# A change to a kernel

A Trainium2 kernel in raw Bass. Each change is traced through the code before it is run; then its result is given, and at the end why.

## The inputs

The reference program's inputs, by name, type and shape:

~~~text
x: float32 [32, 64, 256]
ctx_2048: float32 [32, 64, 256]
L0_attn_w_q: float32 [256, 2048]
L0_attn_b_q: float32 [2048]
L0_attn_w_k: float32 [256, 2048]
L0_attn_b_k: float32 [2048]
L0_attn_w_v: float32 [256, 2048]
L0_attn_b_v: float32 [2048]
L0_attn_w_o: float32 [2048, 256]
L0_attn_b_o: float32 [256]
L0_xattn_w: float32 [256]
L0_xattn_u: float32 [256]
L0_ffn_gate_w: float32 [16, 256]
L0_ffn_expert_up_w: float32 [16, 352, 256]
L0_ffn_expert_down_w: float32 [16, 256, 176]
L0_ffn_shared_up_w: float32 [704, 256]
L0_ffn_shared_down_w: float32 [256, 352]
L1_attn_Wq: float32 [256, 256]
L1_attn_Wk: float32 [256, 256]
L1_attn_Wv: float32 [256, 256]
L1_attn_Wout: float32 [256, 256]
L1_attn_lambda_q1: float32 [8]
L1_attn_lambda_k1: float32 [8]
L1_attn_lambda_q2: float32 [8]
L1_attn_lambda_k2: float32 [8]
L1_attn_rms_weight: float32 [16]
L1_xattn_decay: float32 []
L1_xattn_W_in: float32 [256, 256]
L1_xattn_b_in: float32 [256]
L1_xattn_W_out: float32 [256, 256]
L1_xattn_b_out: float32 [256]
L1_xattn_gamma: float32 [256]
L1_xattn_beta: float32 [256]
L1_ffn_weight: float32 [256, 256]
L1_ffn_rram_variation: float32 [256, 256]
~~~

## The kernel

This version passes the check below. Parts that the changes do not touch are left out, as marked.

~~~python
import math
import numpy as np
import concourse.bass as bass
from concourse import mybir
from contextlib import ExitStack
BATCH, SEQ, DIM = 32, 64, 256
P = 128
KC = DIM // P
TOK = 256
NBLK = BATCH * SEQ // TOK
TC = TOK // P
BB = TOK // SEQ
# ... lines 13 to 15 left out
NGRP = H0 // GH
SCALE0 = float(D0) ** -0.5
LN_EPS = 1e-5
SEQ1 = SEQ + 1
NSEQ = KC * BB
NEXP, IEXP = 16, 176
TOPK = 4
ROWS_X = BATCH * SEQ + P
XW = DIM + 16
LAST = NBLK - 1
HALF = IEXP // 2
NCH = BATCH * SEQ // P
NSH = 2 * NCH
# ... lines 29 to 35 stand in the diff
VW = 2 * D1 + 1
USUB = 8
NUNIT = SUB // USUB * TC
LAMBDA_INIT = 0.8 - 0.6 * float(np.exp(-0.3 * 12))
SCALE1 = float(D1) ** -0.5
RMS_SCALE = 0.125
SUM_LIMIT = 2.0 ** 128 * RMS_SCALE ** 2
ABS_LIMIT = 1.01 * SUM_LIMIT ** 0.5 / RMS_SCALE
TH_X, SC_X = 0.33, 0.5
TH_W, SC_W = 0.2, 0.6
class Chain:
    def __init__(self, eng, sem, block, per_block, first=0):
        self.eng, self.sem, self.per, self.n = eng, sem, per_block, 0
        self.base = first + block * per_block
# ... lines 50 to 58 left out
def wait(eng, sem, count):
    if isinstance(count, int) and count <= 0:
        return
    eng.wait_ge(sem, count)
def memory(nc, st):
    f32, f32r, bf16, i32 = mybir.dt.float32, mybir.dt.float32r, mybir.dt.bfloat16, mybir.dt.int32
    T = {}
# ... lines 66 to 84 left out
    R0 = place(N0, ("xn", [P, TC, DIM]), ("x1", [P, TC, DIM]), ("xg", [P, 2, TC, XW]),
# ... lines 86 to 89 left out
    end = place(G0, ("stat", [P, TC, 6]), ("mv", [P, TC, 2]), ("rstd", [P, TC]), ("half", [P, TC]),
# ... lines 91 to 94 left out
                ("csum", [P, NSEQ]), ("zero", [P, XW]), ("gate_w", [P, KC, NEXP]),
# ... lines 96 to 98 left out
                ("gmask", [P, TC, 4]), ("epad", [P, TC, 24]), ("erep", [P, TC, 24]),
                ("etop", [P, TC, 8]), ("esel", [P, TC, 8]), ("cw", [P, TC, NEXP]),
                ("chosen", [P, TC, NEXP]), ("chosen16", [P, TC, NEXP], bf16),
                ("rowid", [P, TC, NEXP]), ("rtop", [P, TC, 8]), ("same", [P, TC, TOPK, NEXP]),
                ("ident_r", [P, P], f32r), ("slot", [P, NCH, TOPK], i32), ("share", [P, NCH, TOPK]), ("tab", [P, 2], i32), ("ids", [P, NCH], i32), ("fill_i", [P, NEXP], i32),
                ("tab_f", [P, 82]), ("cnt_i", [P, NEXP], i32), ("jcol", [P, 1]))
    assert end <= nc.sbuf_usable_end, (end, nc.sbuf_usable_end)
    up0 = place(W0, ("sh_hi", [P, 2, KC, 2 * IEXP], f32r), ("sh_lo", [P, 2, KC, 2 * IEXP], f32r),
                ("sh_dn", [HALF, 2, 2, DIM]))
    end = place(up0, ("up_hi", [P, NEXP, KC, 2 * IEXP], f32r), ("up_lo", [P, NEXP, KC, 2 * IEXP], f32r),
                ("down", [HALF, NEXP, 2, DIM]))
    assert end <= Q0
    end = place(Q0, ("e_stage", [P, NSTG_E, KC * 2 * IEXP]))
# ... lines 112 to 118 stand in the diff
    place(I0, ("mask1", [P, USUB * SEQ], bf16))
    end = place(W0, ("x3", [P, 5, TC, DIM]))
    assert end <= up0
    end = place(up0, ("x4", [P, 2, TC, DIM]), ("n1", [P, TC, DIM]), ("att", [P, TC, DIM]),
                ("xt1", [P, KC, TOK]), ("att_t", [P, KC, TOK]), ("bc", [P, TC, DIM]), ("ob", [P, TC, DIM]),
                ("rp", [P, TC, 2 * DIM]), ("rq", [P, 2 * DIM]), ("zn", [P, TC, DIM]), ("hi_q", [P, TC, DIM]), ("xa", [P, TC, DIM]),
                ("xq", [P, TC, DIM], bf16), ("xq_t", [P, KC, TOK], bf16), ("k_bd", [P, 2, USUB, SEQ]),
                ("ex", [P, 2, USUB, SEQ]), ("et", [P, 2, 4 * P]),
                ("yg", [P, 2, 2, TC, DIM]), ("v_bd", [P, 2, TC, 2, H1, 2 * VW]),
                ("osc", [P, TC, SUB * 16]), ("d", [P, TC, DIM]), ("sq", [P, TC * DIM]))
    assert end <= Q0
    end = place(N0, ("sum_w0", [P, KC, DIM]), ("sum_w1", [P, KC, DIM]), ("wq_a", [P, KC, DIM]),
                ("wq_b", [P, KC, DIM]), ("wq_r", [P, KC, DIM]))
# ... lines 132 to 143 left out
    T["banks"] = [st.enter_context(nc.psum_tensor(f"bank{n}", [P, 512], f32)) for n in range(8)]
    return T
def attention_and_wkv(nc, T, sem, x, ctx_ch, w_qkv, w_o, b_qkv, b_o, wkv_wu, ident_h, mask_h,
                      decay_h, gate_h, tri_h, base_h, jcol_h, ids_h, blank_h,
                      x_mid, ctx_sum, ctx_total, xn_t, xs, yt, y3, x_sh):
# ... lines 149 to 151 left out
    mid_blk = x_mid.rearrange("(i c p) d -> i p c d", c=TC, p=P)
# ... lines 153 to 155 left out
    (w_hi, w_lo, wo_hi, wo_lo, v, qk, shifted, probs, pt, at_hi, at_lo, xt_hi, xt_lo, xin, xres,
     mask16, bo_row, b_col, xn, x1, xg, xgt, terms, kch, decay, top, vch, ident, ident16) = (
        T[n] for n in """w_hi w_lo wo_hi wo_lo v qk shifted probs pt at_hi at_lo xt_hi xt_lo xin
        xres mask16 bo_row b_col xn x1 xg xgt terms kch decay top vch ident ident16""".split())
    (stat, mv, rstd, half, kstat, kmv, krstd, gstat, gmv, grstd, rowmax, rowsum, rowinv, wu, keep,
     time_w, total_w, csum, zero) = (
        T[n] for n in """stat mv rstd half kstat kmv krstd gstat gmv grstd rowmax rowsum rowinv wu
        keep time_w total_w csum zero""".split())
    (gate_w, tri16, base0, base, lg, r2, gpad, grep, gtop, gsel, gmask, epad, erep, etop, esel, cw,
     chosen, chosen16, rowid, rtop, same, slot, share, tab, tab_f, cnt_i, jcol, ids, fill_i) = (
        T[n] for n in """gate_w tri16 base0 base lg r2 gpad grep gtop gsel gmask epad erep etop esel
        cw chosen chosen16 rowid rtop same slot share tab tab_f cnt_i jcol ids fill_i""".split())
    expd = shifted
    E2V, E2, EV, E, A, A2 = range(6)
# ... lines 170 to 220 left out
    k_chain = sem("k_chain")
    kt_done = sem("kt_done")
    k_copied = sem("k_copied")
    wkv_chain = sem("wkv_chain")
    args_ready = sem("args_ready")
    wexp_done = sem("wexp_done")
    y_ready = sem("y_ready")
    keep_exp = sem("keep_exp")
    time_chain = sem("time_chain")
    c_weighed = sem("c_weighed")
    c_summed = sem("c_summed")
    d_csum = sem("d_csum")
    d_total = sem("d_total")
# ... lines 234 to 240 stand in the diff
    g_rs = sem("g_rs")
    g_norm = sem("g_norm")
    g_chain = sem("g_chain")
    g_tr_done = sem("g_tr_done")
    g_copied = sem("g_copied")
    gate_done = sem("gate_done")
    gate_read = sem("gate_read")
    g_exp_done = sem("g_exp_done")
    chosen_ready = sem("chosen_ready")
    rank_done = sem("rank_done")
    slots_ready = sem("slots_ready")
    tab_ready = sem("tab_ready")
    share_ready = sem("share_ready")
# ... lines 254 to 256 left out
    x2_ready = sem("x2_ready")
# ... lines 258 to 270 left out
    def sync(sp):
# ... lines 272 to 288 left out
        def body(i, last):
            wait(sp, x1_ready, i)
            sp.dma_start(xres[:, :, :], x_blk[i]).then_inc(d_res, 16)
            if not last:
# ... lines 293 to 299 left out
        def wkv_store(i):
            sp.wait_ge(x2_ready, i + 1)
# ... lines 302 to 304 left out
        for dst, src in ((gate_w, gate_h), (tri16, tri_h), (base0, base_h), (jcol, jcol_h),
                         (ids, ids_h), (zero, blank_h)):
# ... lines 307 to 311 left out
        sp.dma_start(xs[1 + NEXP * ROWS_X:1 + NEXP * ROWS_X + P, :], zero[:, :]).then_inc(d_zero, 16)
# ... lines 313 to 319 left out
        wkv_store(0)
        for i in range(2, NBLK):
# ... lines 322 to 324 left out
            wkv_store(i - 1)
        wkv_load(LAST)
        return {"tokens_store": tokens_store, "wkv_store": wkv_store}
    def gpsimd(pool):
        pool.memset(probs[:, :, :], 0.0).then_inc(s_set, 1)
        pool.memset(half[:, :], -0.5).then_inc(s_set, 1)
        pool.memset(xg[:, :, :, :], 0.0).then_inc(s_set, 1)
# ... lines 332 to 350 left out
        def residual(i):
            pool.wait_ge(d_res, 16 * (i + 1))
            pool.tensor_tensor(xres[:, :, :], xres[:, :, :],
                               bo_row[:, :].unsqueeze(1).broadcast_to([P, TC, DIM]),
                               ALU.add).then_inc(res_ready, 1)
        def weigh(i):
            pool.wait_ge(args_ready, i + 1)
            pool.wait_ge(d_ctx, 16 * (i + 1))
            pool.tensor_tensor(top[:, :, 0:SEQ], vch[:, :, :],
                               time_w[:, :].unsqueeze(1).broadcast_to([P, NSEQ, SEQ]),
                               ALU.mult).then_inc(c_weighed, 1)
            pool.wait_ge(c_weighed, i + 1)
            ch = Chain(pool, c_chain, i, HALVINGS - 1)
            for n in range(1, HALVINGS):
                h = SEQ >> n
                ch(pool.tensor_tensor(top[:, :, 0:h], top[:, :, 0:h], top[:, :, h:2 * h], ALU.add))
            ch.end()
            wait(pool, d_csum, 16 * i)
            pool.tensor_tensor(csum[:, :].unsqueeze(2), top[:, :, 0:1], top[:, :, 1:2], ALU.add
                               ).then_inc(c_summed, 1)
# ... lines 371 to 395 stand in the diff
            if not last:
                norm_rstd(i + 1)
            residual(i)
            for j in range(NGRP):
# ... lines 400 to 414 stand in the diff
        pool.wait_ge(d_const, 16 * 5)
        scale_probs(0)
        body(0, True, False)
        body(1, False, False)
        for i in range(2, NBLK):
            body(i, False, i == LAST)
        return {"k_rstd": k_rstd, "weigh": weigh, "g_rstd": g_rstd, "scatter": scatter}
    def tensor(pe):
        def x_transpose(i):
            pe.wait_ge(ln_done, i + 1)
            wait(pe, k_copied, i - 1)
            for c in range(TC):
                for k in range(KC):
# ... lines 428 to 496 left out
                    mm = split3(p_out[:, c, :], at_hi[:, a, e, cols], at_lo[:, a, e, cols],
                                wo_hi[:, h, :], wo_lo[:, h, :],
                                h == 0 and c == 0, h == H0 - 1)
            mm.then_inc(wo_done, 1)
        def ch_transpose(dst_sem, src):
            for c in range(TC):
                for k in range(KC):
                    mm = nc.tensor.transpose(p_misc[:, k * TOK + c * P:k * TOK + c * P + P],
                                             src[:, c, k * P:k * P + P], ident[:, :])
            mm.then_inc(dst_sem, 1)
        def k_transpose(i, x_done):
            pe.wait_ge(k_norm, i + 1)
            pe.wait_ge(x_split, x_done)
            wait(pe, x2_ready, i)
            wait(pe, gate_read, i)
            ch_transpose(kt_done, xk)
        def y_transpose(i, x_done):
            pe.wait_ge(y_ready, i + 1)
            pe.wait_ge(x_split, x_done)
            wait(pe, slots_ready, i)
            for c in range(TC):
                for k in range(KC):
                    mm = nc.tensor.matmul(p_misc[:, c * DIM + k * P:c * DIM + k * P + P],
                                          y_ch[:, k * TOK + c * P:k * TOK + c * P + P],
                                          ident[:, :], start=True, stop=True, is_transpose=True)
            mm.then_inc(yt_done, 1)
        def g_transpose(b):
            pe.wait_ge(g_norm, b + 1)
            pe.wait_ge(x2_ready, b + 1)
            for c in range(TC):
                for k in range(KC):
                    mm = nc.tensor.transpose(p_misc[:, k * TOK + c * P:k * TOK + c * P + P],
                                             xg[:, b % 2, c, k * P:k * P + P], ident[:, :])
            mm.then_inc(g_tr_done, 1)
        def gate(b):
            if b == 0:
# ... lines 533 to 541 left out
        def rank(b, x_done):
            pe.wait_ge(chosen_ready, b + 1)
            pe.wait_ge(x_split, x_done)
# ... lines 545 to 551 left out
        def slot_(i, j, first, last):
            m = NGRP * i + j
            nxt = (j + 2) % NGRP
            more = not (last and j >= 2)
            transpose_probs(m)
            if more:
                if nxt == 0:
                    pe.wait_ge(x_split, i + 2)
                if first and j < 2:
# ... lines 561 to 565 left out
            if not (last and j == NGRP - 1):
                scores(m + 1, (j + 1) % 2)
            if j == 1 and not last:
                x_transpose(i + 1)
            mix_values(m, 0, j % 2)
            if j == 2 and i >= 2:
                rank(i - 2, i + 1 if last else i + 2)
            if more:
                project_qk(m + 2, nxt, 2)
            if j == 0 and i >= 2:
                gate(i - 2)
            if more:
                project_qk(m + 2, nxt, 3)
            if j == 0 and not first:
                k_transpose(i - 1, i + 1)
            if first:
                pe.wait_ge(w_lo_done, OUT_AT[j])
            project_out(m, i, j, 0)
            mix_values(m, 1, j % 2)
            if more:
                if first and j < 2:
                    pe.wait_ge(w_lo_done, QKV_AT[nxt])
                project_v(m + 2, nxt, 0)
                project_v(m + 2, nxt, 1)
            if j == 3 and not first:
                y_transpose(i - 1, i + 1 if last else i + 2)
            project_out(m, i, j, 1)
        def body(i, first, last):
            for j in range(NGRP):
                slot_(i, j, first, last)
        pe.wait_ge(d_ident, 16)
        x_transpose(0)
        pe.wait_ge(x_split, 1)
        for g in range(2):
            pe.wait_ge(w_lo_done, QK_AT[g])
            for hh in range(GH):
                project_qk(g, g, hh)
            pe.wait_ge(w_lo_done, QKV_AT[g])
            for c in range(TC):
                project_v(g, g, c)
            if g == 0:
                pe.wait_ge(s_const16, 1)
# ... lines 608 to 613 left out
        return {"g_transpose": g_transpose, "gate": gate, "rank": rank, "k_transpose": k_transpose,
                "y_transpose": y_transpose}
    def scalar(act):
# ... lines 617 to 659 left out
        def g_copy(b):
# ... lines 661 to 667 left out
        def body(i, first, last):
            for j in range(NGRP):
                m = NGRP * i + j
                nxt = (j + 2) % NGRP
                more = not (last and j >= 2)
# ... lines 673 to 675 left out
                if j == 0 and i >= 2:
                    g_copy(i - 2)
# ... lines 678 to 680 left out
                if not (last and j == NGRP - 1):
# ... lines 682 to 686 left out
                if j == 0 and not first:
                    wkv_k(i - 1)
                attn_hi(m, j, 1)
                if first and j < NGRP - 1:
                    for n in range(SPLIT[j], SPLIT[j + 1]):
                        weights_hi(n)
                if j == 1 and not first:
                    wkv_exp(i - 1)
                if j == 1 and not last:
# ... lines 696 to 714 left out
        for rows in (yt, y3):
            act.dma_start(rows.rearrange("(p r) d -> p r d", p=P),
                          zero[:, 0:DIM].unsqueeze(1).broadcast_to([P, ROWS_X // P, DIM])
                          ).then_inc(d_zero, 16)
        act.dma_start(x_sh[0:P, :], zero[:, 0:DIM]).then_inc(d_zero, 16)
# ... lines 720 to 722 left out
        return {"g_copy": g_copy, "g_exp": g_exp, "wkv_k": wkv_k, "wkv_exp": wkv_exp}
    def vector(dve):
# ... lines 725 to 805 left out
        def k_apply(i, x_done):
            dve.wait_ge(krs, i + 1)
            dve.wait_ge(xt_done, x_done)
# ... lines 809 to 816 left out
        def wkv_args(i):
# ... lines 818 to 840 left out
        def wkv_scan(i):
# ... lines 842 to 853 left out
        def wkv_mix(i):
# ... lines 855 to 862 left out
        def wkv_y(i):
# ... lines 864 to 883 left out
        def wkv_add(i):
            dve.wait_ge(yt_done, i + 1)
            nc.vector.tensor_tensor(x1[:, :, :], x1[:, :, :],
                                    p_misc[:, :].rearrange("p (c d) -> p c d", c=TC),
                                    ALU.add).then_inc(x2_ready, 1)
        G_STEPS = 29
        chains = {}
        def g_stats(b):
            dve.wait_ge(x2_ready, b + 1)
            wait(dve, g_norm, b)
            chains["g"] = ch = Chain(dve, g_chain, b, G_STEPS)
            ch.also(nc.vector.bn_stats(gstat[:, 0, :], x1[:, 0, :]))
            ch(nc.vector.bn_stats(gstat[:, 1, :], x1[:, 1, :]))
            nc.vector.nop(nofuse=True)
            ch.also(nc.vector.bn_aggr(gmv[:, 0, :], gstat[:, 0, :]))
            ch(nc.vector.bn_aggr(gmv[:, 1, :], gstat[:, 1, :]))
            nc.vector.tensor_scalar(gmv[:, :, 1], gmv[:, :, 1], LN_EPS, None, ALU.add
# ... lines 901 to 907 stand in the diff
            ins.then_inc(g_norm, 1)
        def g_soft(b):
            ch = Chain(dve, g_chain, b, G_STEPS)
            ch.n = 4
            dve.wait_ge(gate_done, b + 1)
            logits = p_misc[:, 0:TC * NEXP].rearrange("p (c e) -> p c e", c=TC)
            ch(nc.vector.tensor_reduce(r2[:, 0, :], logits, AX.X, ALU.max))
            nc.vector.tensor_tensor(lg[:, :, :], logits,
                                    r2[:, 0, :].unsqueeze(2).broadcast_to([P, TC, NEXP]),
                                    ALU.subtract).then_inc(gate_read, 1)
        def g_top(b):
            ch = Chain(dve, g_chain, b, G_STEPS)
# ... lines 920 to 963 left out
        def g_slots(b):
# ... lines 965 to 979 left out
            nc.vector.tensor_copy(slot[:, TC * b:TC * b + TC, :], rtop[:, :, 0:TOPK]
                                  ).then_inc(slots_ready, 1)
            assert ch.n == 27
        def g_share(b):
            ch = Chain(dve, g_chain, b, G_STEPS)
            ch.n = 27
            full = [P, TC, TOPK, NEXP]
            ch(nc.vector.tensor_tensor(same[:, :, :, :], rowid[:, :, :].unsqueeze(2).broadcast_to(full),
                                       rtop[:, :, 0:TOPK].unsqueeze(3).broadcast_to(full),
# ... lines 989 to 994 left out
        def tables():
# ... lines 996 to 998 left out
            dve.wait_ge(slots_ready, NBLK)
# ... lines 1000 to 1014 left out
            ch(nc.vector.scalar_tensor_tensor(t_of, e_of, float(ROWS_X), t_of, ALU.mult, ALU.add))
            nc.vector.tensor_copy(fill_i[:, :], base[:, :]).then_inc(tab_ready, 1)
            nc.vector.tensor_scalar(tab[:, 0:1], t_of, float(1 + NEXP * ROWS_X), None, ALU.min
                                    ).then_inc(tab_ready, 1)
            nc.vector.tensor_scalar(tab[:, 1:2], e_of, float(NEXP - 1), None, ALU.min
                                    ).then_inc(tab_ready, 1)
# ... lines 1021 to 1031 left out
        def body(i, first, last):
            for j in range(NGRP):
                m = NGRP * i + j
                more = not (last and j >= 2)
                copy_pt(m, 0)
                copy_pt(m, 1)
                if j == 0:
                    if not first:
                        k_stats(i - 1)
                        k_apply(i - 1, i + 1)
                if not (last and j == NGRP - 1):
                    shift(m + 1)
                attn_lo(m, j, 0)
                if j == 0 and i >= 2:
                    g_soft(i - 2)
# ... lines 1047 to 1049 left out
                if j == 0 and not last:
                    norm_stats(i + 1)
                    norm_apply(i + 1, i)
                if j == 1 and not first:
                    wkv_args(i - 1)
                if not (last and j == NGRP - 1):
                    sums(m + 1)
                if j == 3 and not first:
                    wkv_y(i - 1)
                if j == 2 and not first:
                    wkv_scan(i - 1)
# ... lines 1061 to 1064 left out
                if first and j < NGRP - 1:
                    for n in range(SPLIT[j], SPLIT[j + 1]):
                        weights_lo(n)
                if j == 2 and not first:
                    wkv_mix(i - 1)
                if j == 1 and not last:
                    x_lo(i + 1)
                if j == 1 and i >= 2:
                    g_top(i - 2)
                if j == 3 and not first:
                    wkv_add(i - 1)
                    g_stats(i - 1)
                    g_apply(i - 1)
                if first and j == NGRP - 1:
# ... lines 1079 to 1096 left out
        for n in range(QKV_AT[1] + 3, QKV_AT[2]):
            weights_lo(n)
        body(0, True, False)
        body(1, False, False)
        for i in range(2, NBLK):
            body(i, False, i == LAST)
        return {"k_stats": k_stats, "k_apply": k_apply, "wkv_args": wkv_args, "wkv_scan": wkv_scan,
                "wkv_mix": wkv_mix, "wkv_y": wkv_y, "wkv_add": wkv_add, "g_stats": g_stats,
                "g_apply": g_apply, "g_soft": g_soft, "g_top": g_top, "g_slots": g_slots,
                "g_share": g_share, "tables": tables}
    seen = dict(d_tok=d_tok, d_mid=d_mid, d_scat=d_scat, tab_ready=tab_ready, wo_done=wo_done,
                k_copied=k_copied, d_csum=d_csum, d_total=d_total, yt_done=yt_done,
                scores_done=scores_done, share_ready=share_ready, c_summed=c_summed,
                w_hi_done=w_hi_done, w_lo_done=w_lo_done, ln_chain=ln_chain, k_chain=k_chain,
                sm_chain=sm_chain, time_chain=time_chain, s_set=s_set, keep_exp=keep_exp,
                d_const=d_const, ln_var=ln_var, kvar=kvar, g_var=g_var, ln_rstd=ln_rstd, krs=krs,
                g_rs=g_rs, d_zero=d_zero)
    return {"sync": sync, "gpsimd": gpsimd, "tensor": tensor, "scalar": scalar, "vector": vector}, seen
def experts(nc, T, sem, A, xn_t, x_mid, xs, yt, y3, x_sh, w_up, w_down):
    f32, f32r = mybir.dt.float32, mybir.dt.float32r
    ALU, ACT = mybir.AluOpType, mybir.ActivationFunctionType
    (sh_hi, sh_lo, sh_dn, up_hi, up_lo, down, e_stage, xe, et_hi, et_lo, act_e, act_t, y_sb, x2e, ident,
     tab, fill_i, zero) = (T[n] for n in """sh_hi sh_lo sh_dn up_hi up_lo down e_stage xe et_hi et_lo act_e act_t y_sb
     x2e ident tab fill_i zero""".split())
    bank = T["banks"]
    p_gu = bank[0:2]
    p_y, p_xt, p_at = bank[2], bank[3], bank[4]
# ... lines 1124 to 1131 stand in the diff
    et_done = sem("et_done")
    et_hi_done = sem("et_hi_done")
    et_split = sem("et_split")
    up_done = sem("up_done")
    tanh_done = sem("tanh_done")
    lift_done = sem("lift_done")
    act_ready = sem("act_ready")
    at_done = sem("at_done")
    at_copied = sem("at_copied")
    low_done = sem("low_done")
    sh_ready = sem("sh_ready")
    y_out = sem("y_out")
    gone = dict(d_y=d_y, d_sh=d_sh, y_out=y_out)
    def source(s):
        return s // 2 if s < NSH else NCH + s - NSH
    def expert_slot(w):
        return (sh_hi[:, w], sh_lo[:, w]) if w < 2 else (up_hi[:, w - 2], up_lo[:, w - 2])
    def outputs_read(s):
        return s // 2 if s < NSH else NCH + s - NSH
    def sync(sp, tail):
        def weights(w):
            if w >= NSTG_E:
                sp.wait_ge(up_lo_done, A_PIECES + w - NSTG_E + 1)
            e = w - 2
            sp.dma_start(e_stage[:, w % NSTG_E, :], w_up[:, e]).then_inc(d_w[w % NSTG_E], 16)
            sp.dma_start(down[:, e], w_down[:, e]).then_inc(d_w[w % NSTG_E], 16)
        def stage(w):
            sp.dma_start(e_stage[:, w, :], w_up[:, w + NEXP]).then_inc(d_w[w], 16)
        def lower(w):
            sp.dma_start(sh_dn[:, w], w_down[:, w + NEXP]).then_inc(d_w[w], 16)
        def tokens(ch):
            b, c = ch // TC, ch % TC
            sp.wait_ge(A["d_tok"], 16 * (b + 1))
            wait(sp, et_split, ch - NDE + 1)
            sp.dma_start(xe[:, ch % NXE, 0:DIM].rearrange("p (k t) -> p k t", k=KC),
                         xn_t[b].rearrange("p (k t) -> p k t", k=KC)[:, :, c * P:c * P + P]
                         ).then_inc(d_e[ch % NDE], 16)
        def rows(r):
            q = NCH + r
            wait(sp, et_split, q - NDE + 1)
# ... lines 1172 to 1192 stand in the diff
        sp.wait_ge(A["wo_done"], 2 * NGRP * NBLK)
        tokens(0)
# ... lines 1195 to 1202 stand in the diff
        tokens(3)
        for s in range(NSTEP + 4):
# ... lines 1205 to 1217 stand in the diff
                if ch + 4 < NCH:
# ... lines 1219 to 1227 stand in the diff
                rows(1)
                rows(2)
            if s >= NSH:
                r = s - NSH
                if r + 3 < NTILE:
                    rows(r + 3)
                tail["constants"](r)
    def tensor(pe, tail):
        experts_of = {}
        def split3(out, l_hi, l_lo, r_hi, r_lo, start, stop):
            nc.tensor.matmul(out, l_hi, r_hi, start=start, stop=False, skip_group_check=True)
            nc.tensor.matmul(out, l_hi, r_lo, start=False, stop=False, skip_group_check=True)
            return nc.tensor.matmul(out, l_lo, r_hi, start=False, stop=stop, skip_group_check=True)
        def turn(q):
            pe.wait_ge(d_e[q % NDE], 16 * (q // NDE + 1))
            wait(pe, et_split, q)
            for k in range(KC):
                mm = nc.tensor.transpose(p_xt[:, k * P:k * P + P], xe[:, q % NXE, k * P:k * P + P],
                                         ident[:, :])
            mm.then_inc(et_done, 1)
        def up(s):
# ... lines 1249 to 1255 left out
            else:
# ... lines 1257 to 1259 left out
                if r == 0:
                    pe.wait_ge(A["tab_ready"], 3)
                e = experts_of[r] = pe.value_load(tab[r:r + 1, 1:2], min_val=0, max_val=NEXP - 1)
                w_hi, w_lo = (t[:, bass.ds(e, 1)].rearrange("p a k d -> p (a k) d") for t in (up_hi, up_lo))
# ... lines 1264 to 1275 left out
        def low(s):
            pe.wait_ge(at_copied, s + 1)
            if s < NSH:
                first, last = s % 2 == 0, s % 2 == 1
                if first:
                    wait(pe, sh_ready, s // 2)
                w = sh_dn[:, s % 2]
            else:
                first = last = True
                pe.wait_ge(sh_ready, NCH)
                wait(pe, y_out, s - NSH)
                w = down[:, bass.ds(experts_of[s - NSH], 1)].rearrange("p a h d -> p (a h) d")
            for h in range(2):
                mm = nc.tensor.matmul(p_y[:, 0:DIM], act_t[:, s % 2, h * P:h * P + P], w[:, h, :],
                                      start=first and h == 0, stop=last and h == 1)
            mm.then_inc(low_done, 1)
        tail["g_transpose"](LAST - 1)
        tail["gate"](LAST - 1)
        tail["k_transpose"](LAST, NBLK)
        for s in range(NSTEP + 2):
            if s == NSH:
                turn_act(NSH - 1)
                low(NSH - 2)
                low(NSH - 1)
                turn(source(NSH))
                turn(source(NSH + 1))
            if s < NSTEP:
                up(s)
            if NSH + 2 <= s + 2 < NSTEP:
                turn(source(s + 2))
            if 1 <= s < NSTEP + 1 and s != NSH:
                turn_act(s - 1)
            if s >= 2 and s not in (NSH, NSH + 1):
# ... lines 1309 to 1322 stand in the diff
        def weights_hi(w):
            act.wait_ge(d_w[w % NSTG_E], 32 * (w // NSTG_E + 1))
            nc.scalar.activation(expert_slot(w)[0].rearrange("p k d -> p (k d)"),
                                 e_stage[:, w % NSTG_E, :], ACT.Copy).then_inc(up_hi_done, 1)
        def x_hi(q):
            if q < NCH:
                act.wait_ge(d_e[q % NDE], 16 * (q // NDE + 1))
                src = xe[:, q % NXE, 0:DIM]
                wait(act, up_done, 2 * (q - 1))
            else:
                act.wait_ge(et_done, q - NCH + 1)
                src = p_xt[:, 0:KC * P]
                act.wait_ge(up_done, 2 * min(q - 1, NCH) + max(q - 1 - NCH, 0))
            nc.scalar.activation(et_hi[:, q % 2, :], src, ACT.Copy).then_inc(et_hi_done, 1)
        def tanh(s):
            act.wait_ge(up_done, s + 1)
            wait(act, at_done, s - 1)
            nc.scalar.activation(act_e[:, s % 2, :], p_gu[s % 2][:, 0:IEXP], ACT.Tanh, scale=0.5
                                 ).then_inc(tanh_done, 1)
        def at_copy(s):
# ... lines 1343 to 1348 stand in the diff
        weights_hi(0)
        x_hi(0)
        weights_hi(1)
        for s in range(NSTEP + 1):
            if s == NSH:
                at_copy(NSH - 1)
                x_hi(source(NSH))
                x_hi(source(NSH + 1))
            if s < NSTEP:
                tanh(s)
            if s + 2 < NSTEP and (s >= NSH or s + 2 < NSH and s % 2 == 0):
                x_hi(source(s + 2))
            if s >= 1 and s != NSH:
# ... lines 1362 to 1373 stand in the diff
            dve.wait_ge(up_hi_done, A_PIECES + w + 1)
            hi, lo = expert_slot(w)
            nc.vector.tensor_tensor(lo.rearrange("p k d -> p (k d)"), e_stage[:, w % NSTG_E, :],
                                    hi.rearrange("p k d -> p (k d)").bitcast(f32), ALU.subtract
                                    ).then_inc(up_lo_done, 1)
        def x_lo(q):
            dve.wait_ge(et_hi_done, q + 1)
            src = xe[:, q % NXE, 0:DIM] if q < NCH else p_xt[:, 0:KC * P]
            nc.vector.tensor_tensor(et_lo[:, q % 2, :], src, et_hi[:, q % 2, :].bitcast(f32),
                                    ALU.subtract).then_inc(et_split, 1)
        def lift(s):
            dve.wait_ge(tanh_done, s + 1)
            a, gu = act_e[:, s % 2, :], p_gu[s % 2]
            nc.vector.scalar_tensor_tensor(a, a, 1.0, gu[:, 0:IEXP], ALU.add, ALU.mult
                                           ).then_inc(lift_done, 1)
            dve.wait_ge(lift_done, s + 1)
            nc.vector.tensor_tensor(a, gu[:, IEXP:2 * IEXP], a, ALU.mult).then_inc(act_ready, 1)
        def take(s):
# ... lines 1392 to 1399 stand in the diff
                dve.wait_ge(low_done, s + 1)
                wait(dve, d_y[(r - NYS) % NTAB], 16 * ((r - NYS) // NTAB + 1))
                nc.vector.tensor_scalar(y_sb[:, r % NYS, :], p_y[:, 0:DIM],
                                        xe[:, (NCH + r) % NXE, DIM + 1:DIM + 2], None, ALU.mult
                                        ).then_inc(y_out, 1)
        tail["k_stats"](LAST)
        tail["g_soft"](LAST - 1)
        tail["k_apply"](LAST, NBLK)
        weights_lo(0)
        x_lo(0)
        weights_lo(1)
        for s in range(NSTEP + 2):
            if s == NSH:
                take(NSH - 1)
                x_lo(source(NSH))
                x_lo(source(NSH + 1))
            if s < NSTEP:
                lift(s)
            if s + 2 < NSTEP and (s >= NSH or s + 2 < NSH and s % 2 == 0):
                x_lo(source(s + 2))
            if s < NSH and s % 2 == 0:
# ... lines 1421 to 1448 stand in the diff
            tail["constants"](s - NSH)
    def gpsimd(pool, tail):
        tail["k_rstd"](LAST)
        for n in range(2, 4):
            tail["scatter"](LAST - 2, n)
        tail["weigh"](LAST)
        for n in range(4, 8):
            tail["scatter"](LAST - 2, n)
        for n in range(3):
            tail["scatter"](LAST - 1, n)
        tail["g_rstd"](LAST)
        for n in range(3, 8):
            tail["scatter"](LAST - 1, n)
        for n in range(8):
            tail["scatter"](LAST, n)
        tail["constants"]()
        def store(r):
# ... lines 1466 to 1473 stand in the diff
                out_offset=bass.IndirectOffsetOnAxis(
                    ap=xe[:, (NCH + r) % NXE, DIM:DIM + 1].bitcast(mybir.dt.int32), axis=0),
                in_=y_sb[:, r % NYS, :], in_offset=None, compute_op=ALU.add).then_inc(d_y[r % NTAB], 16)
        for r in range(NTILE):
            store(r)
    return {"sync": sync, "gpsimd": gpsimd, "tensor": tensor, "scalar": scalar, "vector": vector}, gone
def layer1(nc, T, sem, A, E, ctx_sum, ctx_total, summary, x_sh, yt, y3, w_in, b_in, w_out, b_out, w_qk, w_v,
           w_wo, lambdas, rms_col, gamma, beta, w_ffn, rope_h, bd_mask_h, circ_h, mask_h, out):
    f32, bf16 = mybir.dt.float32, mybir.dt.bfloat16
    ALU, ACT, AX = mybir.AluOpType, mybir.ActivationFunctionType, mybir.AxisListType
    sh_blk = x_sh[P:, :].rearrange("(i c p) d -> i p c d", c=TC, p=P)
    out_blk = out.rearrange("(i c p) d -> i p c d", c=TC, p=P)
# ... lines 1486 to 1509 left out
    RSTD = {1: (A["ln_rstd"], NBLK), 2: (A["krs"], NBLK), 3: (A["g_rs"], NBLK), 4: (S["lnr4"], 0)}
# ... lines 1511 to 1514 left out
    PA, PB = {}, {}
# ... lines 1516 to 1703 left out
    def tensor(pe):
        def tenant(which, name, b):
            done, read, at = (("a_done", "a_read", PA[name, b]) if which == "a"
                              else ("b_done", "b_read", PB[name, b]))
            wait(pe, S[read], at)
            return S[done]
# ... lines 1710 to 1715 left out
        def t1(b):
            pe.wait_ge(S["n1_ready"], b + 1)
            done = tenant("a", "t1", b)
            turn(p_a, n1).then_inc(done, 1)
        def val(b):
            done = tenant("b", "val", b)
# ... lines 1722 to 1725 left out
            mm.then_inc(done, 1)
        def qk(b, c):
            done = tenant("a", f"qk{c}", b)
# ... lines 1729 to 1731 left out
            mm.then_inc(done, 1)
        def turn_qk(b, c):
            pe.wait_ge(S["rp_ready"], TC * b + c + 1)
            done = tenant("a", f"turn{c}", b)
            for n in range(4):
                mm = nc.tensor.transpose(p_a[:, n * P:n * P + P], rp[:, c, n * P:n * P + P], ident[:, :])
            mm.then_inc(done, 1)
# ... lines 1739 to 1778 left out
        def mix(b):
            pe.wait_ge(S["d_ready"], 4 * (b + 1))
            done = tenant("b", "circ", b)
# ... lines 1782 to 1784 left out
            mm.then_inc(done, 1)
        def attn_t(b):
            pe.wait_ge(S["att_ready"], b + 1)
            done = tenant("b", "at", b)
            turn(p_b, att).then_inc(done, 1)
        def wout(b):
            pe.wait_ge(S["b_read"], PB["at", b] + 1)
            done = tenant("b", "wout", b)
# ... lines 1793 to 1797 left out
            mm.then_inc(done, 1)
        def xq_transpose(b):
            pe.wait_ge(S["xq_ready"], b + 1)
            done = tenant("b", "xqt", b)
# ... lines 1802 to 1806 left out
            mm.then_inc(done, 1)
        def ffn(b):
            pe.wait_ge(S["b_read"], PB["xqt", b] + 1)
            done = tenant("b", "ffn", b)
# ... lines 1811 to 1816 left out
            mm.then_inc(done, 1)
# ... lines 1818 to 2006 left out
        ch = Chain(dve, A["sm_chain"], 0, 0, 2 * NGRP * NBLK)
# ... lines 2008 to 2165 left out
A_INS = ["x", "ctx_ch", "w_qkv", "w_o", "b_qkv", "b_o", "wkv_wu", "ident", "mask", "decay", "gate", "tri",
         "base", "jcol", "ids", "blank"]
def lay_out(inputs):
# ... lines 2169 to 2197 left out
    put("gate", rows(f["L0_ffn_gate_w"].T))
    tri = np.concatenate([np.triu(np.ones((P, P), np.float32), 1), np.ones((P, P), np.float32)], axis=1)
    put("tri", tri.astype(bf16))
    put("base", np.tile((np.arange(NEXP) * ROWS_X + 1).astype(np.float32), (P, 1)))
    put("jcol", np.arange(P, dtype=np.float32).reshape(P, 1))
    put("ids", (np.arange(BATCH * SEQ, dtype=np.int32) + P).reshape(NCH, P).T)
    blank = np.zeros((P, XW), np.int32)
# ... lines 2205 to 2232 left out
def kernel(**inputs):
# ... lines 2234 to 2240 left out
    x_mid = nc.dram_tensor("x_mid", (BATCH * SEQ, DIM), f32).ap()
    x_sh = nc.dram_tensor("x_sh", (ROWS_X, DIM), f32).ap()
    xn_t = nc.dram_tensor("xn_t", (NBLK, P, KC * TOK), f32).ap()
    xs = nc.dram_tensor("xs", (1 + NEXP * ROWS_X + P, XW), f32).ap()
    yt = nc.dram_tensor("yt", (ROWS_X, DIM), f32).ap()
    y3 = nc.dram_tensor("y3", (ROWS_X, DIM), f32).ap()
    summary = nc.dram_tensor("summary", (BATCH, DIM), f32).ap()
    ctx_sum = nc.dram_tensor("ctx_sum", (P, KC * BATCH), f32).ap()
    ctx_total = nc.dram_tensor("ctx_total", (1,), f32).ap()
    out = nc.dram_tensor("out", (BATCH * SEQ, DIM), f32, kind="ExternalOutput").ap()
    with ExitStack() as st:
        T = memory(nc, st)
        def sem(name):
            return st.enter_context(nc.semaphore(name))
        attend, a = attention_and_wkv(nc, T, sem, *[ap[n] for n in A_INS], x_mid, ctx_sum, ctx_total,
                                      xn_t, xs, yt, y3, x_sh)
        moe, e = experts(nc, T, sem, a, xn_t, x_mid, xs, yt, y3, x_sh, ap["w_up"], ap["w_down"])
        last = layer1(nc, T, sem, a, e, ctx_sum, ctx_total, summary, x_sh, yt, y3,
# ... lines 2259 to 2261 left out
        def _(sp):
            tail = attend["sync"](sp)
            moe["sync"](sp, {**tail, **last["sync_constants"](sp)})
            last["sync"](sp)
        @block.gpsimd
        def _(pool):
            tail = attend["gpsimd"](pool)
            moe["gpsimd"](pool, {**tail, **last["gpsimd_constants"](pool)})
            last["gpsimd"](pool)
        @block.tensor
        def _(pe):
            tail = attend["tensor"](pe)
            moe["tensor"](pe, {**tail, **last["tensor_sums"](pe)})
            last["tensor"](pe)
        @block.scalar
        def _(act):
            tail = attend["scalar"](act)
            moe["scalar"](act, {**tail, **last["scalar_constants"](act)})
            last["scalar"](act)
        @block.vector
        def _(dve):
            tail = attend["vector"](dve)
            moe["vector"](dve, {**tail, **last["vector_constants"](dve)})
            last["vector"](dve)
    r = run_bass_kernel_spmd(nc, [arrays], core_ids=[0])
    return r.results[0]["out"].reshape(BATCH, SEQ, DIM)
~~~

## The check

Each version is built for the chip and then run in the instruction-level simulator with its race detector on. The run must end, and the outputs must be finite and agree with the reference within bounds. A version can fail by a data race, a semaphore race, a deadlock, NaN or inf, wrong values, a read of memory that it has not written, or a refusal by the build. The simulator fills memory that was never written with NaN and refuses most reads of bytes that still belong to an earlier tile.

## Change 1, to the kernel above

~~~diff
--- before.py
+++ after.py
@@ -29,7 +29,7 @@
 NTILE = BATCH * SEQ * TOPK // P + NEXP - 1
 NSTEP = NSH + NTILE
 NTAB = 3
-NSTG_E, NXE, NDE, NYS = 4, 10, 4, 4
+NSTG_E, NXE, NDE, NYS, NX2 = 4, 10, 4, 4, 4
 A_PIECES, A_CONST, A_SET = 16, 5, 12
 H1, D1 = 16, 8
 SUB = 2 * H1
@@ -112,7 +112,7 @@
     assert end <= M0
     end = place(M0, ("et_hi", [P, 2, KC * P], f32r), ("et_lo", [P, 2, KC * P], f32r),
                 ("act_e", [P, 2, IEXP]), ("act_t", [HALF, 2, 2 * P]), ("y_sb", [P, NYS, DIM]),
-                ("x2e", [P, 2, DIM]), ("xe", [P, NXE, XW]))
+                ("x2e", [P, NX2, DIM]), ("xe", [P, NXE, XW]))
     assert end <= I0, (end, I0)
     end = place(Q0, ("qk_bd", [P, 2, 4, TC, 3, SEQ]), ("qk_w", [P, KC, 2 * DIM]))
     assert end <= M0
@@ -234,7 +234,7 @@
     c_chain = sem("c_chain")
     d_zero = sem("d_zero")
     d_tok = sem("d_tok")
-    d_scat = sem("d_scat")
+    d_scat = [sem(f"d_scat{c}") for c in range(TC)]
     id_set = sem("id_set")
     d_gate = sem("d_gate")
     g_var = sem("g_var")
@@ -371,25 +371,26 @@
         def g_rstd(i):
             pool.wait_ge(g_var, i + 1)
             pool.tensor_tensor(grstd[:, :], gmv[:, :, 1], half[:, :], ALU.pow).then_inc(g_rs, 1)
-        def scatter(b, n):
-            c, k = n // TOPK, n % TOPK
+        def scatter(b, n, alone=False):
+            k, c = n // TC, n % TC
             if n == 0:
                 pool.wait_ge(slots_ready, b + 1)
             if b == 0 and n == 0:
                 pool.wait_ge(d_gate, 16 * 6)
-            done = TC * TOPK * b + n
             if n == 0:
                 pool.wait_ge(share_ready, b + 1)
+            wait(pool, d_scat[c], 16 * (TOPK * b + k))
             if k == 0:
                 pool.tensor_copy(xg[:, b % 2, c, DIM:DIM + 1].bitcast(mybir.dt.int32),
                                  ids[:, TC * b + c:TC * b + c + 1]).then_inc(id_set, 1)
             pool.tensor_copy(xg[:, b % 2, c, DIM + 1:DIM + 2], share[:, TC * b + c, k:k + 1]
                              ).then_inc(id_set, 1)
-            pool.wait_ge(id_set, done + done // TOPK + 2)
+            pool.wait_ge(id_set, (TOPK + 1) * TC * b + (2 * (c + 1) if k == 0 else n + 1 + TC))
             pool.indirect_dma_start(
                 out=xs, out_offset=bass.IndirectOffsetOnAxis(ap=slot[:, TC * b + c, k:k + 1], axis=0),
-                in_=xg[:, b % 2, c, :], in_offset=None).then_inc(d_scat, 16)
-            pool.wait_ge(d_scat, 16 * (done + 1))
+                in_=xg[:, b % 2, c, :], in_offset=None).then_inc(d_scat[c], 16)
+            if alone:
+                pool.wait_ge(d_scat[c], 16 * (TOPK * b + k + 1))
         def body(i, first, last):
             if not first:
                 k_rstd(i - 1)
@@ -400,15 +401,15 @@
                 b = i - 2 if j == NGRP - 1 else i - 3
                 n = 2 * ((j + 1) % NGRP)
                 if j < NGRP - 1 and b >= 0:
-                    scatter(b, n)
+                    scatter(b, n, True)
                 if not (last and j == NGRP - 1):
                     scale_probs(NGRP * i + j + 1)
                 if j == 1 and not first:
                     weigh(i - 1)
                 if j == NGRP - 1 and b >= 0:
-                    scatter(b, n)
+                    scatter(b, n, True)
                 if b >= 0:
-                    scatter(b, n + 1)
+                    scatter(b, n + 1, True)
             if not first:
                 g_rstd(i - 1)
         norm_rstd(0)
@@ -901,7 +902,8 @@
                                     ).then_inc(g_var, 1)
         def g_apply(b):
             dve.wait_ge(g_rs, b + 1)
-            wait(dve, d_scat, 16 * TC * TOPK * (b - 1))
+            for c in range(TC):
+                wait(dve, d_scat[c], 16 * TOPK * (b - 1))
             for c in range(TC):
                 ins = nc.vector.tensor_scalar(xg[:, b % 2, c, 0:DIM], x1[:, c, :], gmv[:, c, 0:1],
                                               grstd[:, c:c + 1], ALU.subtract, ALU.mult)
@@ -1124,8 +1126,8 @@
     at_view = p_at[0:HALF, 0:2 * P]
     d_w = [sem(f"d_w{n}") for n in range(NSTG_E)]
     d_e = [sem(f"d_e{n}") for n in range(NDE)]
-    d_x2e = [sem(f"d_x2e{n}") for n in range(2)]
-    d_sh = [sem(f"d_sh{n}") for n in range(2)]
+    d_x2e = [sem(f"d_x2e{n}") for n in range(NX2)]
+    d_sh = [sem(f"d_sh{n}") for n in range(NX2)]
     d_y = [sem(f"d_y{n}") for n in range(NTAB)]
     d_pad = sem("d_pad")
     up_hi_done, up_lo_done = A["w_hi_done"], A["w_lo_done"]
@@ -1172,21 +1174,17 @@
             wait(sp, d_y[(r - NXE) % NTAB], 16 * ((r - NXE) // NTAB + 1))
             if r == 0:
                 sp.wait_ge(d_pad, 16 * NEXP)
-                sp.wait_ge(A["d_scat"], 16 * NBLK * TC * TOPK)
+                for c in range(TC):
+                    sp.wait_ge(A["d_scat"][c], 16 * NBLK * TOPK)
             first = sp.value_load(tab[r:r + 1, 0:1], min_val=0, max_val=NEXP * ROWS_X + 1)
             sp.dma_start(xe[:, q % NXE, :], xs[bass.ds(first, P), :]).then_inc(d_e[q % NDE], 16)
-        def pad(e):
-            if e == 0:
-                sp.wait_ge(A["tab_ready"], 3)
-            first = sp.value_load(fill_i[0:1, e:e + 1], min_val=0, max_val=NEXP * ROWS_X + 1 - P)
-            sp.dma_start(xs[bass.ds(first, P), :], zero[:, :]).then_inc(d_pad, 16)
         def residual(ch):
-            wait(sp, d_sh[ch % 2], 16 * (ch // 2))
+            wait(sp, d_sh[ch % NX2], 16 * (ch // NX2))
             sp.wait_ge(A["d_mid"], 16 * (ch // TC + 1))
-            sp.dma_start(x2e[:, ch % 2, :], x_mid[ch * P:ch * P + P, :]).then_inc(d_x2e[ch % 2], 16)
+            sp.dma_start(x2e[:, ch % NX2, :], x_mid[ch * P:ch * P + P, :]).then_inc(d_x2e[ch % NX2], 16)
         def store_shared(ch):
             sp.wait_ge(sh_ready, ch + 1)
-            sp.dma_start(x_sh[P + ch * P:2 * P + ch * P, :], x2e[:, ch % 2, :]).then_inc(d_sh[ch % 2], 16)
+            sp.dma_start(x_sh[P + ch * P:2 * P + ch * P, :], x2e[:, ch % NX2, :]).then_inc(d_sh[ch % NX2], 16)
         sp.wait_ge(A["scores_done"], NGRP * NBLK)
         stage(0)
         stage(1)
@@ -1195,8 +1193,8 @@
         lower(0)
         lower(1)
         tokens(1)
-        residual(0)
-        residual(1)
+        for ch in range(3):
+            residual(ch)
         weights(2)
         tokens(2)
         weights(3)
@@ -1205,13 +1203,13 @@
             if s < NSH and s % 2 == 0:
                 if 4 + s // 2 < NEXP + 2:
                     weights(4 + s // 2)
-                if s >= 4:
-                    residual(s // 2)
+                if 4 <= s < 2 * NCH - 2:
+                    residual(s // 2 + 1)
             if s == 1:
                 tail["tokens_store"](LAST - 1)
+            if s == 6:
+                tail["wkv_store"](LAST)
             if s == 8:
-                tail["wkv_store"](LAST)
-            if s == 11:
                 tail["tokens_store"](LAST)
             if s < NSH and s % 2 == 1:
                 ch = (s - 1) // 2
@@ -1219,9 +1217,6 @@
                     tokens(ch + 4)
                 if ch >= 1:
                     store_shared(ch - 1)
-            if NSH - 14 <= s < NSH:
-                for e in ((0, 1) if s == NSH - 14 else (2, 3) if s == NSH - 13 else (s - NSH + 16,)):
-                    pad(e)
             if s == NSH:
                 rows(0)
                 store_shared(NCH - 1)
@@ -1309,14 +1304,14 @@
                 low(s - 2)
             if s == 3:
                 pe.wait_ge(A["k_copied"], NBLK)
+                tail["y_transpose"](LAST, NBLK)
+            if s == 4:
                 tail["rank"](LAST - 1, NBLK)
             if s == 6:
-                tail["y_transpose"](LAST, NBLK)
-            if s == 8:
                 tail["g_transpose"](LAST)
+            if s == 7:
+                tail["gate"](LAST)
             if s == 9:
-                tail["gate"](LAST)
-            if s == 12:
                 tail["rank"](LAST, NBLK)
             tail["sums"](s - NSH)
     def scalar(act, tail):
@@ -1343,6 +1338,11 @@
             act.wait_ge(at_done, s + 1)
             wait(act, low_done, s - 1)
             nc.scalar.activation(act_t[:, s % 2, :], at_view, ACT.Copy).then_inc(at_copied, 1)
+        def pad(e):
+            if e == 0:
+                act.wait_ge(A["tab_ready"], 3)
+            first = act.value_load(fill_i[0:1, e:e + 1], min_val=0, max_val=NEXP * ROWS_X + 1 - P)
+            act.dma_start(xs[bass.ds(first, P), :], zero[:, :]).then_inc(d_pad, 16)
         tail["g_copy"](LAST - 1)
         tail["g_exp"](LAST - 1)
         tail["wkv_k"](LAST)
@@ -1362,12 +1362,15 @@
                 at_copy(s - 1)
             if s < NSH and s % 2 == 0:
                 weights_hi(2 + s // 2)
-            if s == 2:
+            if s == 0:
                 tail["wkv_exp"](LAST)
-            if s == 8:
+            if s == 6:
                 tail["g_copy"](LAST)
-            if s == 10:
+            if s == 7:
                 tail["g_exp"](LAST)
+            if NSH - 18 <= s < NSH - 10:
+                for e in range(2):
+                    pad(2 * (s - NSH + 18) + e)
             tail["constants"](s - NSH)
     def vector(dve, tail):
         def weights_lo(w):
@@ -1392,8 +1395,8 @@
             if s < NSH:
                 ch = s // 2
                 dve.wait_ge(low_done, s + 1)
-                dve.wait_ge(d_x2e[ch % 2], 16 * (ch // 2 + 1))
-                nc.vector.scalar_tensor_tensor(x2e[:, ch % 2, :], p_y[:, 0:DIM], 0.5, x2e[:, ch % 2, :],
+                dve.wait_ge(d_x2e[ch % NX2], 16 * (ch // NX2 + 1))
+                nc.vector.scalar_tensor_tensor(x2e[:, ch % NX2, :], p_y[:, 0:DIM], 0.5, x2e[:, ch % NX2, :],
                                                ALU.mult, ALU.add).then_inc(sh_ready, 1)
             else:
                 r = s - NSH
@@ -1421,28 +1424,27 @@
                 weights_lo(2 + s // 2)
             if s >= 2 and (s - 2 >= NSH or s % 2 == 1 and s != NSH + 1):
                 take(s - 2)
+            if s == 0:
+                tail["wkv_args"](LAST)
             if s == 1:
-                tail["wkv_args"](LAST)
+                tail["wkv_scan"](LAST)
+                tail["wkv_mix"](LAST)
             if s == 2:
+                tail["wkv_y"](LAST)
+            if s == 3:
                 tail["g_top"](LAST - 1)
-            if s == 3:
-                tail["wkv_scan"](LAST)
             if s == 4:
+                tail["wkv_add"](LAST)
+                tail["g_stats"](LAST)
+            if s == 5:
                 tail["g_slots"](LAST - 1)
                 tail["g_share"](LAST - 1)
-                tail["wkv_mix"](LAST)
-            if s == 5:
-                tail["wkv_y"](LAST)
+                tail["g_apply"](LAST)
             if s == 7:
-                tail["wkv_add"](LAST)
-                tail["g_stats"](LAST)
+                tail["g_soft"](LAST)
             if s == 8:
-                tail["g_apply"](LAST)
+                tail["g_top"](LAST)
             if s == 10:
-                tail["g_soft"](LAST)
-            if s == 11:
-                tail["g_top"](LAST)
-            if s == 13:
                 tail["g_slots"](LAST)
                 tail["g_share"](LAST)
                 tail["tables"]()
@@ -1466,8 +1468,8 @@
             pool.wait_ge(y_out, r + 1)
             if r == 0:
                 pool.wait_ge(A["d_zero"], 16 * 4)
-                for n in range(2):
-                    pool.wait_ge(d_sh[n], 16 * (NCH // 2))
+                for n in range(NX2):
+                    pool.wait_ge(d_sh[n], 16 * (NCH // NX2))
             wait(pool, d_y[r % NTAB], 16 * (r // NTAB))
             pool.indirect_dma_start(
                 out=(x_sh, yt, y3)[r % NTAB],
~~~

### Trace

Step 1. The hunks in order.
- `NX2 = 4` is added.
- `x2e` grows from `[P, 2, DIM]` to `[P, NX2, DIM]`.
- `d_scat` becomes a list of TC = 2 semaphores.
- `scatter` changes its n mapping, its `id_set` counts and its waits, and gains `alone`.
- The body calls to `scatter` pass True.
- `g_apply` waits on both `d_scat` entries.
- `d_x2e` and `d_sh` become NX2 entries.
- `rows(0)` waits on both `d_scat` entries, and `pad` leaves SP.
- `residual` and `store_shared` index by `ch % NX2`; their prefetch runs three ahead.
- `wkv_store(LAST)` and the second `tokens_store` move to s == 6 and s == 8.
- On PE, `y_transpose(LAST)` moves to s == 3, `rank(LAST - 1)` to 4, `g_transpose` to 6, `gate` to 7, `rank(LAST)` to 9.
- `pad` appears on ACT, and the ACT tail calls move earlier.
- `take` uses NX2.
- The DVE tail calls are reordered.
- Pool's `store(0)` waits on NX2 entries of `d_sh`.

Step 2. Space. `x2e` grows by 2 * 256 * 4 = 2048 bytes per partition, guarded by `assert end <= I0`. The values of M0 and I0 are in lines left out, so the total cannot be formed.

Step 3. `scatter` counts. With `k, c = n // TC, n % TC`, n = 0..7 gives (k,c) = (0,0), (0,1), (1,0) ... (3,1). Increments of `id_set` in a block run 2, 4, 5, 6, 7, 8, 9, 10. The wait gives 2*(0+1) = 2, 2*(1+1) = 4, then n+1+TC = 5 for n = 2 and 10 for n = 7. The base is (TOPK+1)*TC*b = 10b. Every count agrees.

Step 4. Is the share column rewritten while a scatter still reads it? `wait(pool, d_scat[c], 16 * (TOPK * b + k))` precedes the copy. For b = 5, c = 1, k = 2 it is 16*22, which is every earlier scatter of that c. At most one DMA per semaphore is therefore in flight, which meets the Trainium skill's DMA page: two in flight on one semaphore can satisfy a wait early. `g_apply(7)` waits for 16*4*6 = 384 on both, meaning blocks 0 to 5, and block 5 was the last user of `xg[:, 1]`. The final wait is 16*8*4 = 512 per entry. These hold.

Step 5. `x2e` ring. `residual` 0, 1, 2 are issued first; even s from 4 to 28 gives ch 3 to 15, so all 16 are covered. `residual(4)` at s = 6 waits `d_sh[0]` >= 16; `store_shared(0)` was issued at s = 3. `take` for ch = 4 waits `d_x2e[0]` >= 32. Pool waits 16*4 on each entry, four stores each. The ring closes.

Step 6. `pad` on ACT. NSH = 32, so s = 14..21 gives e = 0..15, sixteen DMAs matching `sp.wait_ge(d_pad, 16 * NEXP)`. `act.wait_ge(A["tab_ready"], 3)` covers the `fill_i` copy, the first of three increments on `tab_ready`. ACT already issues DMAs that read `zero`, so a DMA from this queue is legal. Nothing here fails on its own.

Step 7. The PE tail. At s == 3 PE now runs `tail["y_transpose"](LAST, NBLK)` with LAST = 7. Its lines are `pe.wait_ge(y_ready, i + 1)`, `pe.wait_ge(x_split, x_done)` and `wait(pe, slots_ready, i)`, so it needs `slots_ready` >= 7. Who supplies that? `g_slots(b)` increments `slots_ready` once, on the copy into `slot`, and `tables` waits for `NBLK` = 8 in all, so the seventh increment comes from `g_slots(6)`, that is `g_slots(LAST - 1)`.

Step 8. Where does `g_slots(LAST - 1)` now stand? DVE at s == 4 runs `tail["wkv_add"](LAST)` and `tail["g_stats"](LAST)`; `g_slots(LAST - 1)` comes at s == 5. `wkv_add(7)` starts with `dve.wait_ge(yt_done, i + 1)`, so `yt_done` >= 8. That increment is `mm.then_inc(yt_done, 1)` at the end of `y_transpose`, once per block; blocks 0 to 6 give 7 and the eighth is `y_transpose(7)` itself.

Step 9. Do these waits close a cycle? PE holds in `y_transpose(7)` for `slots_ready` >= 7. DVE holds in `wkv_add(7)` for `yt_done` >= 8. DVE's stream is in order, so it cannot reach `g_slots(6)`; PE cannot issue the transposes behind its own wait. Could `slots_ready` already be 7? The attention body calls per-block work two blocks behind: at i = 7, `g_soft(i - 2)` and `g_top(i - 2)` handle block 5. The tail does `g_soft(LAST - 1)` and at s == 3 `g_top(LAST - 1)`, so block 6 has no slots before the tail. The value is 6.

Step 10. The same wait from the other side: `rank(LAST - 1)`, which feeds block 6, was moved to PE s == 4, behind `y_transpose(7)` at s == 3. In the old order `rank(LAST - 1)` was at s == 3, `g_slots` at DVE s == 4, `y_transpose` at s == 6 and `wkv_add` at s == 7, so the value 7 was available. The change inverts that order on both engines while the wait on `slots_ready` stays.

Step 11. A second place. `g_stats(7)` opens `Chain(dve, g_chain, b, G_STEPS)` with base 7*29 = 203, but `g_slots(6)` and `g_share(6)`, which carry steps up to 29 of block 6, now come after it. The body of `Chain` is left out, yet a wait at base plus n could not be met with those steps still to come. This lies behind step 9 and is not needed for it.

Step 12. Remaining order. The chain `g_apply(7)` at DVE s == 5, `g_transpose` at PE 6, `g_copy` at ACT 6, `gate` at PE 7, `g_soft` at DVE 7, `g_top` at 8, `rank` at PE 9, `g_slots` at DVE 10 is in dependency order. It is never reached.

Step 13. Weighing. The stall of step 9 is met on every schedule: PE waits for `slots_ready` 7, DVE waits for `yt_done` 8, each behind the other. The chain count of step 11 would be met next. The space assertion is a possible earlier failure and its operands are unseen. The forecast is a deadlock early in the expert phase.

Verdict before the run: it deadlocks (chance of passing: 3 in 100).

### Result

The version deadlocked.

~~~text
DeadlockException: Deadlock detected!
simulate(): machine quiescent with 18 timeline(s) still parked — deadlock:
  Core 0: DVE waits for ACT, ACT waits for PE, PE waits for DVE.
  Core 0: DVE is stuck at I-20463 (TensorScalarPtr, kernel.py:1390): tanh_done (Sem201) is 4 and must be >= 5. ACT I-16382 (Activation, kernel.py:1335) would add 1, but comes 1 instruction after I-16381, where ACT is stuck; 106 more instruction
~~~

## Trying a fix

Steps 7 to 10 found it. PE's `y_transpose(7)` at s == 3 precedes `up(4)`, so `tanh(4)` cannot run and `tanh_done` stays 4. DVE therefore parks in `lift(4)`, needing 5, even before step 9's `wkv_add(7)`. The repair also orders step 11's chain. The message is cut.

~~~diff
--- before.py
+++ after.py
@@ -1305,7 +1305,7 @@
             if s == 3:
                 pe.wait_ge(A["k_copied"], NBLK)
+                tail["rank"](LAST - 1, NBLK)
+            if s == 4:
                 tail["y_transpose"](LAST, NBLK)
-            if s == 4:
-                tail["rank"](LAST - 1, NBLK)
             if s == 6:
                 tail["g_transpose"](LAST)
@@ -1435,9 +1435,9 @@
                 tail["g_top"](LAST - 1)
             if s == 4:
+                tail["g_slots"](LAST - 1)
+                tail["g_share"](LAST - 1)
                 tail["wkv_add"](LAST)
                 tail["g_stats"](LAST)
             if s == 5:
-                tail["g_slots"](LAST - 1)
-                tail["g_share"](LAST - 1)
                 tail["g_apply"](LAST)
             if s == 7:
~~~

PE issues `rank(6)` at s == 3, whose `chosen_ready` comes from DVE's `g_top(6)` at s == 3. At s == 4 `g_slots(6)` supplies `slots_ready` 7, then `y_transpose(7)` supplies `yt_done` 8 to `wkv_add(7)`. Block 6's chain steps again precede `g_stats(7)`. Counts and space do not change. The remaining risk is a race in the earlier tail or in `pad` on ACT that the deadlock hid; the printed waits show none, so a pass is likely. Chance of passing: 83 in 100.

The patched version passed the check.

The run confirms that the new order ends and agrees with the reference; the patched version was not run on a chip. The patch cures the fault: `rank(6)` and `up(4)` now run ahead of PE's wait for `slots_ready` 7. That `g_slots(6)` needs the result of `rank(6)` rests on left-out lines; that it stands behind `lift(4)`, and so behind `up(4)`, is printed. It gives up one step for `y_transpose(LAST)`, from s == 3 to s == 4, still ahead of the old s == 6. Neither hunk was tested alone, but the printed waits call for both. With the PE hunk alone, `wkv_add(7)` would still stand ahead of `g_slots(6)`, which is the cycle of step 9. With the DVE hunk alone, `lift(4)` would still wait for `up(4)` behind PE's wait. Whether `Chain` needs the DVE hunk too rests on left-out lines.

## Why change 1 failed

The rule comes from the code: engine streams run in order, so a wait cannot be met by work queued behind it on the same engine, directly or through other engines. What protected these lines before the change was the order of PE and DVE. On PE the attention body runs `rank(i - 2)` at j == 2 and `y_transpose(i - 1)` at j == 3, and the old tail kept that order. On DVE the old tail ran `g_slots(6)` at s == 4, ahead of `wkv_add(7)` at s == 7, and PE had issued `up(4)` before its wait at s == 6. By the code a chip would hang too (not run).

The trace in hindsight. The trace's forecast of a deadlock was right. Steps 7 and 10 decided it: the wait for 7, and `rank(6)` queued behind it on PE.

Step 9 is false in "DVE holds in `wkv_add(7)` for `yt_done` >= 8", and step 13 repeats it. DVE stops earlier, in `lift(4)`, since `lift(s)` precedes the tail calls at s == 4.

Step 11, which step 13 takes as certain, rested on the left-out body of `Chain`, and the results do not settle it: the patched version puts `g_slots(6)` and `g_share(6)` back ahead of `g_stats(7)`, so the other order was never reached. Step 2's space doubt is settled, since the build went through. Step 9's value of 6 leaned on left-out calls of `g_slots` in the body.

To carry over. When tail work is reordered across engines, list for each moved wait the instruction that makes its last increment, and follow that producer's inputs back to see whether any now stands behind the wait on the same engine.
